# A change to a kernel

A Trainium2 kernel in raw Bass. Each change is traced through the code before it is run; then its result is given, and at the end why.

## The inputs

From the reference program:

~~~python
kernel_name = 'mk_conv_preact_d2_conv_nhwc128_r2_2c2d84'
~~~

The reference program's inputs, by name, type and shape:

~~~text
x: float32 [1, 256, 256, 64]
L0_conv_mask: float32 [1, 256, 256]
L0_conv_ln_in_w: float32 [64]
L0_conv_ln_in_b: float32 [64]
L0_conv_w_ap: float32 [64, 64]
L0_conv_b_ap: float32 [64]
L0_conv_w_ag: float32 [64, 64]
L0_conv_b_ag: float32 [64]
L0_conv_w_bp: float32 [64, 64]
L0_conv_b_bp: float32 [64]
L0_conv_w_bg: float32 [64, 64]
L0_conv_b_bg: float32 [64]
L0_conv_w_g: float32 [64, 64]
L0_conv_b_g: float32 [64]
L0_conv_w_z: float32 [64, 64]
L0_conv_b_z: float32 [64]
L0_conv_ln_out_w: float32 [64]
L0_conv_ln_out_b: float32 [64]
L1_conv_alpha_in: float32 [1]
L1_conv_beta_in: float32 [1]
L1_conv_W_la: float32 [64, 64]
L1_conv_b_la: float32 [64]
L1_conv_W_ga: float32 [64, 64]
L1_conv_b_ga: float32 [64]
L1_conv_W_lb: float32 [64, 64]
L1_conv_b_lb: float32 [64]
L1_conv_W_gb: float32 [64, 64]
L1_conv_b_gb: float32 [64]
L1_conv_alpha_o: float32 [1]
L1_conv_beta_o: float32 [1]
L1_conv_W_go: float32 [64, 64]
L1_conv_b_go: float32 [64]
L1_conv_W_lo: float32 [64, 64]
L1_conv_b_lo: float32 [64]
~~~

## The kernel

This version passes the check below. Parts that the changes do not touch are left out, as marked.

~~~python
import numpy as np
from contextlib import ExitStack
import concourse.bass as bass
from concourse import mybir
ROWS = 256
COLS = 256
CH = 64
P = 128
ROW = 2 * CH
GR = 4
NG = ROWS // GR
BANK = 512
CHUNK = 16
NQ = CH // CHUNK
LOAD_ROWS = 16
LOAD_SLOTS = 4
# ... lines 17 to 21 left out
HG = HR // GR
HS = 4
AHEAD = 4
PR1 = 16
# ... lines 26 to 34 stand in the diff
AP = 2
W_G = NQ * QW
# ... lines 37 to 41 left out
UB = 8
SPLIT_ROWS = ((0, 2, 4, 6), (0, 2, 3, 5, 7))
EPS = 1e-5
Z_SCALE = 2.0 ** 8
# ... lines 46 to 56 stand in the diff
    i32 = mybir.dt.int32
    ALU = mybir.AluOpType
    ACT = mybir.ActivationFunctionType
    ds = bass.ds
    x_tok = x[0].rearrange("r (p q) c -> p r (q c)", q=2)
# ... lines 62 to 67 stand in the diff
        def sb(name, cols, dt=f32):
            return ctx.enter_context(nc.sbuf_tensor(name, [P, cols], dt))
        def sem(name):
            return ctx.enter_context(nc.semaphore(name))
        XT_ALL = sb("XT_ALL", NG * BANK)
        XT = XT_ALL[:, :].rearrange("p (r n) -> p r n", n=P)
        halves = XT_ALL[:, :].bitcast(f16)
        AB = sb("AB", 2 * 2 * CHUNK * ROWS)
        CF = sb("CF", C_N)
# ... lines 77 to 79 left out
        ONES3 = sb("ONES3", P, bf16)
        MS = sb("MS", 2 * BANK)
        S1 = sb("S1", BANK)
        WK = sb("WK", 8 * BANK)
        BIASR = sb("BIASR", W_G, bf16)
        REC = sb("REC", 6 * NG)
        rows_tmp = sb("rows_tmp", 2 * ROWS // 4)
        VEC = sb("VEC", V_N)
        T = sb("T", 36)
        table_tmp = sb("table_tmp", 12)
        PS = ctx.enter_context(nc.psum_tensor("PS", [P, 8, BANK], f32))
        w_hi, w_lo = (EFF[:, 0:E_Z].bitcast(f16)[:, i * E_Z:(i + 1) * E_Z] for i in range(2))
        def half(g, i):
            return halves[:, ds(g * (2 * BANK) + i * BANK, BANK)]
# ... lines 94 to 102 left out
        ones = CF[:, C_ONES:C_ONES + P]
        bias_all = RAW[:, 0:W_Z]
        shift_all = EFF[:, E_Z:E_N]
        xs = AB[:, 0:LOAD_SLOTS * LOAD_ROWS * ROW].rearrange("p (s r m) -> p s r m", s=LOAD_SLOTS, m=ROW)
        at = LOAD_SLOTS * LOAD_ROWS * ROW
        def part(n):
# ... lines 109 to 122 stand in the diff
        lnb_all = part(P)
        diag = part(P)
        out_sq = part(P)
        assert at <= 2 * 2 * CHUNK * ROWS
# ... lines 127 to 129 left out
        kt = AB[:, 0:PS1 * PR1 * P].rearrange("p (s n) -> p s n", s=PS1)
        ob = AB[:, PS1 * PR1 * P:2 * PS1 * PR1 * P].rearrange("p (s n) -> p s n", s=PS1)
# ... lines 132 to 137 stand in the diff
        pn = WK[:, 0:2 * BANK].rearrange("p (s r m) -> p s r m", s=2, m=ROW)
        pt = WK[:, 6 * BANK:8 * BANK].rearrange("p (s n) -> p s n", s=2)
        sg = [WK[:, 4 * BANK:5 * BANK], WK[:, 5 * BANK:6 * BANK], MS[:, 0:BANK], MS[:, BANK:2 * BANK]]
# ... lines 141 to 147 stand in the diff
        ident_in = sem("ident_in")
        mask_in = sem("mask_in")
# ... lines 150 to 153 left out
        tr_done = sem("tr_done")
        xt_ready = sem("xt_ready")
        bn_done = sem("bn_done")
# ... lines 157 to 163 stand in the diff
        var_ready = sem("var_ready")
        std_ready = sem("std_ready")
        norm_ready = sem("norm_ready")
        folded = sem("folded")
        hi_done = sem("hi_done")
        lo_done = sem("lo_done")
        lo_done_v = sem("lo_done_v")
# ... lines 171 to 174 left out
        weights_ready = sem("weights_ready")
        mm1_done = sem("mm1_done")
# ... lines 177 to 184 stand in the diff
        msk_done = sem("msk_done")
        msk_done_v = sem("msk_done_v")
# ... lines 187 to 211 left out
        z_done = sem("z_done")
        y_done = sem("y_done")
# ... lines 214 to 220 stand in the diff
                body(i)
            with eng.Fori(peeled, n if last is None else n - 1) as i:
                body(i)
            if last is not None:
# ... lines 225 to 233 stand in the diff
            v = u % 4
            fours = n4 + u // 4
            if v in MASKS_V:
                return msk_done_v, fours * len(MASKS_V) + MASKS_V.index(v) + 1
            return msk_done, fours * MASKS_P + sum(w not in MASKS_V for w in range(v + 1))
        def mask_tile(eng, n4, u):
            rows = maskT[:, :, ds(n4 * (4 * PR) + u * PR, PR)]
            return eng.tensor_tensor(ab[:, :, :, ds(n4 * (4 * PR) + u * PR, PR)], sig[:, u],
                                     rows.unsqueeze(2).to_broadcast([P, 2, 2 * CHUNK, PR]), ALU.mult)
        def reached(eng, semaphore, value):
            if not isinstance(value, int) or value > 0:
                eng.wait_ge(semaphore, value)
        @block.sync
        def _(sp):
            def load_x(row, s):
                for h in range(2):
                    sp.dma_start(xs[:, s, h * LOAD_ROWS // 2:(h + 1) * LOAD_ROWS // 2, :],
                                 x_tok[:, ds(row + h * LOAD_ROWS // 2, LOAD_ROWS // 2), :]).then_inc(xs_in[s], 16)
            sp.dma_start(CF[:, :], consts).then_inc(ident_in, 16)
            load_x(0 * LOAD_ROWS, 0)
            load_x(1 * LOAD_ROWS, 1)
            sp.dma_start(maskn.rearrange("p (h c) -> p h c", h=2),
                         mask[0].rearrange("(h p) c -> p h c", h=2)).then_inc(mask_in, 16)
            load_x(2 * LOAD_ROWS, 2)
            load_x(3 * LOAD_ROWS, 3)
            with sp.Fori(1, ROWS // LOAD_ROWS // LOAD_SLOTS) as t4:
                for s in range(LOAD_SLOTS):
                    row = sp.snap(t4 * (LOAD_SLOTS * LOAD_ROWS) + s * LOAD_ROWS)
# ... lines 262 to 269 stand in the diff
                    sp.dma_start(RAW[:, :], w1).then_inc(raw1_in, 16)
                def store_pair(q, pair):
                    sp.wait_ge(st_ready, q * CHUNK + (2 * pair + 2 + CH * layer))
# ... lines 273 to 293 left out
                def load_rows(row, s):
                    for h in range(2):
                        sp.dma_start(xb[:, s, h * HR // 2:(h + 1) * HR // 2, :],
                                     x_tok[:, ds(row + h * HR // 2, HR // 2), :]).then_inc(xb_in[s], 16)
# ... lines 298 to 300 left out
                if layer == 1:
# ... lines 302 to 309 left out
                    for s in range(2):
                        sp.wait_ge(p_stored[s], 16 * (CH // 4) * 5)
# ... lines 312 to 343 left out
                with sp.Fori(0, NB // 2 - 1) as b2:
                    for s in range(2):
                        for h in range(2):
                            slot = 2 * s + h
# ... lines 348 to 359 left out
        def _(pe):
            def mm(dst, lhsT, rhs, start=True, stop=True):
                return nc.tensor.matmul(dst, lhsT, rhs, start=start, stop=stop)
            pe.wait_ge(ident_in, 16)
            def transpose_loads(t4):
                for s in range(LOAD_SLOTS):
                    for u in range(LG):
# ... lines 367 to 372 left out
                        last.then_inc(tr_done, 1)
# ... lines 374 to 383 left out
            def small(pairs):
                smalls[0] += 1
                pe.wait_ge(small_in, smalls[0])
                for args in pairs:
                    last = mm(*args)
                last.then_inc(small_out, 1)
# ... lines 390 to 392 left out
            pe.wait_ge(consts_in, 16 * N_CONSTS)
# ... lines 394 to 396 left out
            def fold_weights():
                small([(PS[:, 5, 0:W_G], drop, wW[:, 0:W_G], True, False),
                       (PS[:, 5, 0:W_G], lnb_col, RAW[:, 0:W_G], False, False),
                       (PS[:, 5, 0:W_G], bsel, brow0[0:2, 0:W_G], False, True),
                       (PS[:, 6, 0:P], drop, wW[:, W_G:W_Z], True, False),
                       (PS[:, 6, 0:P], lnb_col, RAW[:, W_G:W_Z], False, False),
                       (PS[:, 6, 0:P], bsel, brow0[0:2, W_G:W_Z], False, True),
                       (PS[:, 6, P:2 * P], cm, wW[:, W_Z:W_N]),
                       (PS[:, 6, 2 * P:3 * P], lnb_all, RAW[:, W_Z:W_N], True, False),
# ... lines 406 to 442 stand in the diff
                    dst = bank[:, r * ROW:(r + 1) * ROW]
                    hi, lo = (half(g, i)[:, r * P:(r + 1) * P] for i in range(2))
                    mm(dst, hi, w_hi[:, ds(column, ROW)], True, False)
                    mm(dst, hi, w_lo[:, ds(column, ROW)], False, False)
                    return mm(dst, lo, w_hi[:, ds(column, ROW)], False, True)
# ... lines 448 to 481 left out
                def project_gate(g):
# ... lines 483 to 486 left out
                    else:
# ... lines 488 to 490 left out
                        mm(bank, hi, half(g, 1), False, True).then_inc(gate1_done, 1)
                def chunk(q):
# ... lines 493 to 506 left out
                    for c in range(CHUNK):
                        reached(pe, free, q * CHUNK + (max(c - 3, 0) + CH * layer))
                        for h in range(2):
                            dst = PS[:, 4 + c % 4, h * ROWS:(h + 1) * ROWS]
# ... lines 511 to 518 left out
                if layer == 1:
# ... lines 520 to 522 left out
                    pe.wait_ge(x1split_done, NG)
                pe.wait_ge(folded, layer + 1)
                if layer == 0:
                    pe.wait_ge(lo_done, AHEAD)
# ... lines 527 to 536 stand in the diff
                        add_bias(0, n, False).then_inc(proj_done[1], 1)
                for q in range(NQ):
                    chunk(q)
                if layer == 1:
                    small([(PS[:, 7, 0:1], ones, T[:, 0:1])])
# ... lines 542 to 544 left out
                    for step in range(NG + 2):
                        g = step
                        if g < NG:
# ... lines 548 to 550 left out
                            mm(PS[:, 4 + g % 2, :], EFF[:, E_Z:E_N],
                               kt[:, g // PG1 % PS1, g % PG1 * BANK:(g % PG1 + 1) * BANK]).then_inc(z1_done, 1)
# ... lines 553 to 567 left out
                for step in range(NG + 3):
# ... lines 569 to 590 left out
                    if 0 <= g < NG:
# ... lines 592 to 596 left out
                        else:
                            pe.wait_ge(sg_done, NG)
# ... lines 599 to 604 left out
                pe.wait_ge(y_done, NG)
                pe.wait_ge(pt_ready, NG)
# ... lines 607 to 613 left out
        def _(act):
            def transposed(t4):
                for g in range(LG * LOAD_SLOTS):
                    n = t4 * (LG * LOAD_SLOTS) + g
                    act.wait_ge(tr_done, n + 1)
                    nc.scalar.activation(XT[:, ds(n * GR, GR), :].rearrange("p r n -> p (r n)"), PS[:, g % 4, :],
                                         ACT.Copy).then_inc(xt_ready, 1)
            transposed(0)
            act.wait_ge(mask_tr, 1)
            nc.scalar.activation(maskT.rearrange("p q r -> p (q r)"), PS[:, 7, :], ACT.Copy).then_inc(mask_ready, 1)
# ... lines 624 to 626 left out
            def load_table(function):
                nc.scalar.activation(table_tmp[:, tables[0]:tables[0] + 1], CF[:, C_ONES:C_ONES + 1], function)
                tables[0] += 1
            def root(n, dst, src, ahead=True):
                if ahead:
                    load_table(ACT.Sqrt)
                act.wait_ge(var_ready, n)
# ... lines 634 to 659 stand in the diff
                    for u in us:
                        n = q * NP + (n8 * UB + u)
                        act.wait_ge(proj_done[layer], n + 1)
                        if layer == 0:
                            done = masks_before(q * (NP // 4) + n8 * (UB // 4) - 1, u)
# ... lines 665 to 670 left out
                def chunk(q, last=False):
# ... lines 672 to 678 left out
                    for c in range(CHUNK):
# ... lines 680 to 687 left out
                        if layer == 1:
                            nc.scalar.activation(st1[:, s, c % 2], PS[:, 4 + c % 4, :], ACT.Identity,
                                                 scale=T[:, 29:30]).then_inc(st_ready, 1)
                        else:
# ... lines 692 to 694 left out
                            nc.scalar.activation(sqp, PS[:, 4 + c % 4, :], ACT.Square).then_inc(sqp_ready, 1)
                gates(0, 0, range(AP))
                rounds(act, chunk, NQ, 1, lambda q: chunk(q, last=True))
                if layer == 1:
                    def gate1_steps(g0, ks, evictions):
                        for k in ks:
# ... lines 701 to 703 left out
                            nc.scalar.activation(gate1[:, k % 4], PS[:, k % 4, :], ACT.Sigmoid,
                                                 bias=T[:, 32:33], scale=T[:, 28:29]).then_inc(gate1_ready, 1)
                            if evictions:
                                evict(g - 4, k - 4)
                    def evict(g, k):
# ... lines 709 to 712 left out
                        nc.scalar.activation(ob[:, s, k % PG1 * BANK:(k % PG1 + 1) * BANK], PS[:, 6 + k % 2, :],
                                             ACT.Copy).then_inc(ob_ready, 1)
# ... lines 715 to 730 left out
                def finish_steps(g0, n_steps, lo):
                    for k in range(n_steps):
                        g = g0 + k
                        if lo[0] <= k < lo[1]:
                            act.wait_ge(tb_done, g + 1)
                            reached(act, z_done, g - 1)
                            nc.scalar.activation(pt[:, k % 2], PS[:, 4 + k % 2, :], ACT.Copy).then_inc(pt_ready, 1)
                            ahead = isinstance(g, int) and g < AHEAD
                            act.wait_ge(g_done, g + 1)
                            reached(act, xadd_done, g - 3)
                            nc.scalar.activation(sg[k % 4], PS[:, k if ahead else k % 2, :], ACT.Sigmoid,
                                                 scale=T[:, 22:23]).then_inc(sg_done, 1)
                        if lo[2] <= k < lo[3]:
                            h = g - 4
                            act.wait_ge(x1tr_done, h + 1)
                            act.wait_ge(bn_done, h + (1 + NG))
# ... lines 747 to 750 left out
                with act.Fori(1, NG // 16) as i:
                    finish_steps(i * 16, 16, (0, 16, 0, 16))
                finish_steps(NG, 4, (0, 0, 0, 4))
                root(NT + 3, T[:, 5:6], T[:, 4:5])
                root(NT + 4, T[:, 17:18], T[:, 16:17], ahead=False)
# ... lines 756 to 770 stand in the diff
                        if u not in MASKS_V:
                            pool.wait_ge(prod_done[0], q * NP + (n4 * 4 + (u + 1)))
                            mask_tile(nc.gpsimd, n4, u).then_inc(msk_done, 1)
            pool.wait_ge(weights_ready, 1)
            def finish_steps(g0, n_steps, lo):
                for k in range(n_steps):
                    g = g0 + k
                    if lo[0] <= k < lo[1]:
# ... lines 779 to 785 left out
                        dst = pn[:, k % 2].rearrange("p r (q c e) -> p q c r e", q=2, e=2)
                        rs = rstd2[:, 1, ds(g * GR, GR)].unsqueeze(1).unsqueeze(3)
                        nc.gpsimd.tensor_tensor(dst[:, 1], src[:, 1, :, u * GR:(u + 1) * GR, :],
                                                rs.to_broadcast([P, CH // 2, GR, 2]), ALU.mult).then_inc(pn_done_p, 1)
                    if lo[2] <= k < lo[3]:
                        h, slot, u = g - 3, (k - 3) // HG % HS, (k - 3) % HG
                        if u == 0:
                            pool.wait_ge(xb_in[slot], g0 * 2 + (32 if k >= 3 else 0))
                        pool.wait_ge(y_done, h + 1)
                        rows = xb[:, slot, u * GR:(u + 1) * GR, :].rearrange("p r m -> p (r m)")
                        nc.gpsimd.tensor_tensor(rows, rows, sg[(k + 1) % 4], ALU.add).then_inc(xadd_done, 1)
# ... lines 797 to 805 left out
            def x1_sum(g, k):
                reached(pool, back_done, g - 3)
                nc.gpsimd.tensor_tensor(x1sum[:, k % 4], half(g, 0), half(g, 1), ALU.add).then_inc(x1sum_done, 1)
# ... lines 809 to 814 left out
        def _(dve):
            steps = [0]
            counts = {"small": 0}
            def step(ins):
                steps[0] += 1
                ins.then_inc(dve_step, 1)
                dve.wait_ge(dve_step, steps[0])
# ... lines 822 to 847 left out
            def largest_weight(meanwhile=lambda: None, with_bias=False):
# ... lines 849 to 854 left out
                V.tensor_scalar(diag, ident, col(20), None, ALU.mult).then_inc(small_in, 1)
# ... lines 856 to 870 left out
            def split_weights(done):
                gates = w_hi[:, E_G:E_Z], w_lo[:, E_G:E_Z], wW[:, W_G:W_Z]
                tiles = [gates]
                for t in range(2):
                    rows = slice(t * CH, (t + 1) * CH)
# ... lines 876 to 878 left out
                for hi, lo, w in tiles:
                    ins = V.tensor_copy(hi, w)
                    ins.then_inc(dve_step, 1)
                steps[0] += len(tiles)
                dve.wait_ge(dve_step, steps[0])
                for hi, lo, w in tiles[:-1]:
                    V.tensor_tensor(lo, w, hi, ALU.subtract).then_inc(dve_step, 1)
# ... lines 886 to 888 left out
                done(V.tensor_tensor(lo, w, hi, ALU.subtract))
            step(V.memset(BROW[:, :], 0.0))
            step(V.memset(EFF[:, :], 0.0))
# ... lines 892 to 898 stand in the diff
                    dve.wait_ge(xt_ready, n + 1)
                    V.bn_stats(REC[:, ds(n * 6, 6)], XT[:, ds(n * GR, GR), :].rearrange("p r n -> p (r n)")
                               ).then_inc(bn_done, 1)
            with dve.Fori(0, ROWS // LOAD_ROWS // LOAD_SLOTS) as t4:
                record(t4)
            dve.wait_ge(bn_done, NG)
            group_norm(1)
            dve.wait_ge(consts_in, 16 * N_CONSTS)
            V.tensor_scalar(cs, NCF[:, L_CM:L_CM + P], col(6), None, ALU.mult).then_inc(small_in, 1)
# ... lines 908 to 914 left out
            V.tensor_scalar(lnb_all, ones, VEC[:, V_OB:V_OB + 1], None, ALU.mult).then_inc(small_in, 1)
# ... lines 916 to 925 left out
            step(V.scalar_tensor_tensor(col(24), PS[:, 7, 2 * P:2 * P + 1], float(CH), col(24), ALU.mult, ALU.add))
            step(V.tensor_copy(col(26), PS[:, 6, 3 * P:3 * P + 1]))
            step(V.scalar_tensor_tensor(col(24), col(26), col(26), col(24), ALU.mult, ALU.add))
            V.tensor_scalar(col(24), col(24), 3.0, 1e-20, ALU.mult, ALU.add).then_inc(bound_ready, 1)
            step(V.tensor_scalar(MS[:, 0:BANK], MS[:, 0:BANK], col(22), None, ALU.mult))
# ... lines 931 to 991 stand in the diff
            step(V.tensor_scalar(col(24), col(24), 2.0, None, ALU.mult))
# ... lines 993 to 999 stand in the diff
                        n = q * NP + (n8 * UB + u)
                        dve.wait_ge(sig_done, n + (1 + NQ * NP * layer))
# ... lines 1002 to 1011 left out
                def chunk(q):
                    with dve.Fori(0, NP // UB) as n8:
                        products(q, n8)
                    for c in range(CHUNK):
                        s = (c // 2) % 2
                        dve.wait_ge(st_ready, q * CHUNK + (c + 1 + CH * layer))
                        if layer == 0:
                            reached(dve, acc_done, q * CHUNK + c)
                            V.tensor_tensor(S1[:, :], S1[:, :], st[:, s, :, c % 2], ALU.add).then_inc(s1_done, 1)
                            dve.wait_ge(sqp_ready, q * CHUNK + (c + 1))
                            dve.wait_ge(s1_done, q * CHUNK + (c + 1))
                            V.tensor_tensor(S2, S2, sqp, ALU.add).then_inc(acc_done, 1)
# ... lines 1024 to 1030 stand in the diff
                    rounds(dve, chunk, NQ, 0)
                dve.wait_ge(acc_done, CH * (layer + 1))
                if layer == 0:
# ... lines 1034 to 1036 left out
                    V.tensor_scalar(var, var, 0.0, EPS, ALU.max, ALU.add).then_inc(var_ready, 1)
                    dve.wait_ge(std_ready, NT + 2)
                    def rstd_rows(i):
                        def rows(tile):
# ... lines 1041 to 1047 left out
                else:
                    V.bn_aggr(T[:, 0:2], REC[:, :]).then_inc(small_in, 1)
# ... lines 1050 to 1052 left out
                    V.scalar_tensor_tensor(col(3), col(7), col(7), col(1), ALU.mult, ALU.add).then_inc(small_in, 1)
                    answer()
                    V.tensor_scalar(col(4), PS[:, 7, 2:3], 1.0 / P, EPS, ALU.mult, ALU.add).then_inc(var_ready, 1)
# ... lines 1056 to 1058 left out
                    V.tensor_tensor(col(8), VEC[:, V_BO:V_BO + 1], col(7), ALU.subtract).then_inc(small_in, 1)
# ... lines 1060 to 1062 left out
                    def outputs(g, k):
                        dve.wait_ge(z1_done, g + 1)
                        dve.wait_ge(gate1_ready, g + 1)
                        V.scalar_tensor_tensor(gate1[:, k % 4], PS[:, 4 + k % 2, :], col(34), gate1[:, k % 4],
                                               ALU.add, ALU.mult).then_inc(y1_done, 1)
                        dve.wait_ge(x1sum_done, g + 1)
                        dve.wait_ge(y1_done, g + 1)
                        V.scalar_tensor_tensor(x1sum[:, k % 4], x1sum[:, k % 4], col(24), gate1[:, k % 4],
                                               ALU.mult, ALU.add).then_inc(o_done, 1)
# ... lines 1072 to 1075 left out
                def finish_steps(g0, n_steps, lo):
                    for k in range(n_steps):
                        g = g0 + k
                        if lo[0] <= k < lo[1]:
# ... lines 1080 to 1084 left out
                            dst = pn[:, k % 2].rearrange("p r (q c e) -> p q c r e", q=2, e=2)
                            tile = src[:, 0, :, u * GR:(u + 1) * GR, :]
                            rs = rstd2[:, 0, ds(g * GR, GR)].unsqueeze(1).unsqueeze(3)
                            ins = V.tensor_tensor(dst[:, 0], tile, rs.to_broadcast([P, CH // 2, GR, 2]), ALU.mult)
# ... lines 1089 to 1114 left out
                if layer == 0:
# ... lines 1116 to 1126 left out
                    V.tensor_scalar(col(16), col(7), -1.0, EPS, ALU.mult, ALU.add).then_inc(var_ready, 1)
# ... lines 1128 to 1134 left out
                    largest_weight(lambda: V.tensor_scalar(shift_all, ones, col(8), None, ALU.mult).then_inc(small_in, 1),
# ... lines 1136 to 1155 left out
def shape_constants():
    k = np.arange(P)
    par, c = k // CH, k % CH
    same = (par[:, None] == par[None, :])
    eye = np.eye(P)
    consts = np.zeros((P, C_N))
    consts[:, C_ID:C_ID + P] = eye
    consts[:, C_GM:C_GM + P] = (c[:, None] // 2 == c[None, :] // 2) / 4
    consts[:, C_ONES:C_ONES + P] = 1
    consts[:, C_E0] = c == 0
    consts[:, C_NE0] = c != 0
    consts[:, C_E1] = c == 1
    consts[:, C_E2] = c == 2
# ... lines 1169 to 1187 stand in the diff
    import ml_dtypes
    a = {k: np.asarray(v) for k, v in inputs.items()}
    def weights(gate_a, gate_b, lin_a, lin_b, gate_o, lin_o):
        four = np.stack([gate_a, gate_b, lin_a, lin_b], 1).reshape(CH, 2, 2, NQ, CHUNK)
# ... lines 1192 to 1204 left out
    names1 = [L1 + n for n in ("W_ga", "W_gb", "W_la", "W_lb", "W_go", "W_lo")]
    bias0 = [L0 + n for n in ("b_ag", "b_bg", "b_ap", "b_bp", "b_g", "b_z")]
# ... lines 1207 to 1213 stand in the diff
        "w0": weights(*(a[n] for n in names0)),
        "w1": weights(*(a[n].T for n in names1)),
        "bias0": biases(*(a[n] for n in bias0)),
        "bias1": biases(*(a[n] for n in bias1)),
# ... lines 1218 to 1224 stand in the diff
    args = [nc.dram_tensor(n, v.shape, mybir.dt.from_np(v.dtype), kind="ExternalInput").ap()
            for n, v in arrays.items()]
    out = nc.dram_tensor("out", (1, ROWS, COLS, CH), mybir.dt.float32, kind="ExternalOutput").ap()
    build(nc, *args, out)
    r = run(nc, [arrays], core_ids=[0])
    return r.results[0]["out"]
~~~

## The check

Each version is built for the chip and then run in the instruction-level simulator with its race detector on. The run must end, and the outputs must be finite and agree with the reference within bounds. A version can fail by a data race, a semaphore race, a deadlock, NaN or inf, wrong values, a read of memory that it has not written, or a refusal by the build. The simulator fills memory that was never written with NaN and refuses most reads of bytes that still belong to an earlier tile. The race detector takes semaphore waits and drains, with what follows from them, as order. Queue order serves between TensorE's matmuls and transposes, except in the row-tile case below; on another engine it does not order a compute instruction's write after an earlier compute instruction's read, whatever the distance. It also counts as data races, when nothing orders them, two engines on one PSUM bank and 32-partition quadrant, reads included; two matmuls from different row tiles of one tiling mode into one bank and quadrant; and two Pool instructions in which different Q7 cores both read or both write the same 16 partitions, the cores being counted from each operand's start partition. A wait on an engine's compute instruction covers its earlier compute instructions. Most reads of SBUF or PSUM bytes last written under another tensor's name are refused, padding included.

## Change 1, to the kernel above

~~~diff
--- before.py
+++ after.py
@@ -26,9 +26,11 @@
 PG1 = PR1 // GR
 PS1 = 4
 NB1 = ROWS // PR1
-SPREAD_LAG = 5
-TG = 16
-NT = NG // TG
+QD = 4
+SIZES = (16, 16, 16, 8, 8)
+STARTS = tuple(sum(SIZES[:t]) for t in range(len(SIZES)))
+NT = len(SIZES)
+TAIL = 12
 QW = 4 * CHUNK
 PR = 2 * GR
 NP = ROWS // PR
@@ -46,11 +48,10 @@
 W_TOP = 2.0 ** 13
 X_TOP = 2.0 ** 15
 BIAS_SHARE = 2.0 ** -20
-SEL = 32 * 2 + 2 + 2 * (TG - 1) + 30
 C_ID, C_GM, C_ONES, C_E0, C_NE0, C_E1, C_E2, C_N = 0, 128, 256, 384, 385, 386, 387, 388
 L_CM, L_DROP, L_SEL, L_ECOL, L_BSEL, L_N = 0, 128, 256, 384, 512, 640
 V_LNW, V_LNB, V_OW, V_OB, V_AI, V_BI, V_AO, V_BO, V_N = range(9)
-def build(nc, x, mask, w0, w1, bias0, bias1, vecs, consts, norm_consts, spread, ones3, out):
+def build(nc, x, mask, w0, w1, bias0, bias1, vecs, consts, norm_consts, ones3, out):
     f32 = mybir.dt.float32
     bf16 = mybir.dt.bfloat16
     f16 = mybir.dt.float16
@@ -62,6 +63,7 @@
     out_tok = out[0].rearrange("r (p q) c -> p r (q c)", q=2)
     p_dram = nc.dram_tensor("p_scratch", [P, CH // 2, 2 * ROWS * 2], f32, kind="Internal").ap()
     k_dram = nc.dram_tensor("k_scratch", [2, CH, ROWS, P], f32, kind="Internal").ap()
+    r_dram = nc.dram_tensor("r_scratch", [QD, 2 * NG // QD, BANK], f32, kind="Internal").ap()
     p_blocks = p_dram.rearrange("p c (q r e) -> p (c q) (r e)", q=2, e=2)
     ctx = ExitStack()
     with ctx:
@@ -109,14 +111,15 @@
             nonlocal at
             at += n
             return AB[:, at - n:at]
-        zn = xs.rearrange("p s r m -> p (s r m)")[:, 0:8 * BANK].rearrange("p (s n) -> p s n", s=8)
+        flat = xs.rearrange("p s r m -> p (s r m)")
+        zn = flat[:, 0:4 * BANK].rearrange("p (s n) -> p s n", s=4)
+        sq = flat[:, 4 * BANK:8 * BANK].rearrange("p (s n) -> p s n", s=4)
         NCF = part(L_N)
         maskn = part(2 * COLS)
         brow0 = part(W_N)
-        spread_sb = part(TG * P // 2).bitcast(bf16)
-        sq = part(2 * BANK).rearrange("p (s n) -> p s n", s=2)
+        rb_ab = flat[:, 8 * BANK:16 * BANK].rearrange("p (s n) -> p s n", s=2)
         ve, sd, rt, tmp = (part(BANK) for _ in range(4))
-        parts3 = part(BANK // 2).bitcast(bf16)
+        spare_bf = part(P // 2).bitcast(bf16)
         cs = part(P)
         wW = part(W_N)
         lnb_col = part(P)
@@ -132,6 +135,9 @@
         gate1 = WK[:, 0:4 * BANK].rearrange("p (s n) -> p s n", s=4)
         x1sum = WK[:, 4 * BANK:8 * BANK].rearrange("p (s n) -> p s n", s=4)
         st1 = WK[:, 4 * BANK:8 * BANK].rearrange("p (s e n) -> p s e n", s=2, e=2)
+        rb_wk = WK[:, :].rearrange("p (s n) -> p s n", s=2)
+        def scale_quad(k):
+            return rb_wk[:, k % 4] if k % 4 < 2 else rb_ab[:, k % 4 - 2]
         sig = WK[:, 0:4 * BANK].rearrange("p (s q k r) -> p s q k r", s=4, q=2, r=PR)
         st = WK[:, 4 * BANK:8 * BANK].rearrange("p (s n e) -> p s n e", s=2, e=2)
         sqp = WK[:, 2 * BANK:3 * BANK]
@@ -141,7 +147,7 @@
         maskT = MS[:, 0:BANK].rearrange("p (q r) -> p q r", q=2)
         S2 = MS[:, BANK:2 * BANK]
         brow1 = MS[:, 0:W_N]
-        spare, spare_bf = rows_tmp[:, :], WK[:, 8 * BANK - P // 2:8 * BANK].bitcast(bf16)
+        spare = rows_tmp[:, :]
         bias_rest, bias_sum = WK[:, 4 * BANK:4 * BANK + W_G], WK[:, 5 * BANK:5 * BANK + W_G]
         bias_part = WK[:, 6 * BANK:6 * BANK + W_G // 2].bitcast(bf16)
         rstd2 = S1[:, :].rearrange("p (q r) -> p q r", q=2)
@@ -157,7 +163,6 @@
         mask_tr = sem("mask_tr")
         mask_ready = sem("mask_ready")
         dve_step = sem("dve_step")
-        dve_chain = sem("dve_chain")
         s1_done = sem("s1_done")
         small_in = sem("small_in")
         small_out = sem("small_out")
@@ -177,8 +182,11 @@
         zc_done = sem("zc_done")
         sq_ready = sem("sq_ready")
         mm2_done = sem("mm2_done")
-        rb_ready = sem("rb_ready")
-        bc_done = sem("bc_done")
+        rows_ready = sem("rows_ready")
+        rows_stored = sem("rows_stored")
+        rb_set = sem("rb_set")
+        rb_in = [sem(f"rb_in{s}") for s in range(4)]
+        hi_done_a = sem("hi_done_a")
         zn_done = sem("zn_done")
         proj_done = [sem(f"proj_done{layer}") for layer in range(2)]
         sig_done = sem("sig_done")
@@ -214,7 +222,7 @@
         xadd_done = sem("xadd_done")
         x1tr_done = sem("x1tr_done")
         x1t_ready = sem("x1t_ready")
-        N_CONSTS = 6
+        N_CONSTS = 5
         block = ctx.enter_context(nc.Block())
         def rounds(eng, body, n, peeled, last=None, done=0):
             for i in range(done, peeled):
@@ -225,9 +233,11 @@
                 last(n - 1)
         def new_x_bank(g):
             return g % 2 + (0 if isinstance(g, int) and g >= NG - 2 else 2)
-        LOWS_V = [u for u in range(TG) if u % 3 == 1]
-        def low_count(u):
-            return NG - TG + sum(v not in LOWS_V for v in range(u + 1))
+        LOWS_V = [n for n in range(NG - TAIL, NG) if n % 3 == 1]
+        def low_done(n):
+            if n in LOWS_V:
+                return lo_done_v, LOWS_V.index(n) + 1
+            return lo_done, n + 1 - sum(m <= n for m in LOWS_V)
         MASKS_V = (1,)
         MASKS_P = 4 - len(MASKS_V)
         def masks_before(n4, u):
@@ -262,8 +272,28 @@
                     sp.wait_ge(tr_done, t4 * (LG * LOAD_SLOTS) + LG * (s + 1 - LOAD_SLOTS))
                     load_x(row, s)
             for dst, src in ((NCF, norm_consts), (VEC[:, :], vecs), (RAW[:, :], w0),
-                             (brow0[0:2, :], bias0), (spread_sb, spread), (ONES3[:, :], ones3)):
+                             (brow0[0:2, :], bias0), (ONES3[:, :], ones3)):
                 sp.dma_start(dst, src).then_inc(consts_in, 16)
+            def store_rows(t):
+                sp.wait_ge(rows_ready, t + 1)
+                k0, k1 = STARTS[t] // QD, (STARTS[t] + SIZES[t]) // QD
+                for j in range(QD):
+                    sp.dma_start(r_dram[j, 2 * k0:2 * k1, :], rt[32 * j:32 * j + 2 * (k1 - k0), :]
+                                 ).then_inc(rows_stored, 16)
+            def load_scales(t):
+                sp.wait_ge(rows_stored, 16 * QD * (t + 1))
+                for k in range(STARTS[t] // QD, (STARTS[t] + SIZES[t]) // QD):
+                    if k < 4:
+                        sp.wait_ge(rb_set, 4)
+                    else:
+                        sp.wait_ge(zn_done, QD * (k - 3))
+                    for q in range(2):
+                        rows = r_dram[:, 2 * k + q, :].unsqueeze(0).to_broadcast([CH - 1, QD, BANK])
+                        dst = scale_quad(k)[q * CH + 1:(q + 1) * CH, :].rearrange("p (j n) -> p j n", j=QD)
+                        sp.dma_start(dst, rows).then_inc(rb_in[k % 4], 16)
+            for t in range(NT):
+                store_rows(t)
+                load_scales(t)
             for layer in range(2):
                 if layer == 0:
                     sp.wait_ge(small_out, 4)
@@ -406,37 +436,30 @@
                        (PS[:, 6, 2 * P:3 * P], ones[0:2, :], brow0[0:2, W_Z:W_N], False, True),
                        (PS[:, 6, 3 * P:3 * P + 1], RAW[:, W_Z:W_N], VEC[:, V_OB:V_OB + 1], True, False),
                        (PS[:, 6, 3 * P:3 * P + 1], brow0[0:2, W_Z:W_N], ones[0:2, 0:1], False, True)])
-            def spread_rstd(t, u):
-                if u == 0:
-                    pe.wait_ge(rb_ready, t + 1)
-                reached(pe, zn_done, t * TG + max(u - 1, 0))
-                mm(PS[:, 5 + u % 2, :], spread_sb[:, u * P:(u + 1) * P], parts3).then_inc(bc_done, 1)
-            def round_(t):
-                spread = 0
-                for u in range(TG + 1):
-                    if u < TG:
-                        reached(pe, sq_ready, t * TG + (u - 3))
-                        mm(PS[:, u % 4, :], cs, XT[:, ds(t * (TG * GR) + u * GR, GR), :].rearrange("p r n -> p (r n)")
-                           ).then_inc(mm1_done, 1)
-                    if u >= 1:
-                        v = u - 1
-                        pe.wait_ge(sq_ready, t * TG + (v + 1))
-                        if v == 0:
-                            reached(pe, var_ready, t + 1)
-                        s0 = L_SEL + 30 - 2 * v
-                        mm(PS[0:96, 4, :], NCF[:, s0:s0 + 96], sq[:, v % 2], v == 0, v == TG - 1).then_inc(mm2_done, 1)
-                    if isinstance(t, int) and t == 0:
-                        if u == SPREAD_LAG:
-                            fold_weights()
-                        if u == 2 * SPREAD_LAG:
-                            small([(PS[:, 7, P:2 * P], ones, diag),
-                                   (PS[:, 7, 2 * P:2 * P + 1], out_sq, ones[:, 0:1])])
-                    elif SPREAD_LAG <= u < TG:
-                        for _ in range(1 if (u - SPREAD_LAG) % 2 or u == TG - 1 else 2):
-                            spread_rstd(t - 1, spread)
-                            spread += 1
-                assert spread in (0, TG)
-            rounds(pe, round_, NT, 2)
+            def centre(n):
+                reached(pe, sq_ready, n - 3)
+                mm(PS[:, n % 4, :], cs, XT[:, n * GR:(n + 1) * GR, :].rearrange("p r n -> p (r n)")).then_inc(mm1_done, 1)
+            def variances(t, a):
+                if a == 0 and t == 1:
+                    pe.wait_ge(folded, 1)
+                elif a == 0 and t > 1:
+                    pe.wait_ge(var_ready, t)
+                s0 = L_SEL + 30 - 2 * a
+                for j in range(QD):
+                    n = STARTS[t] + QD * a + j
+                    pe.wait_ge(sq_ready, n + 1)
+                    nc.tensor.matmul(PS[32 * j:32 * j + 32, 4 + t % 2, :], NCF[:, s0:s0 + 32], sq[:, n % 4],
+                                     start=a == 0, stop=a == SIZES[t] // QD - 1).then_inc(mm2_done, 1)
+            quads = [(t, a) for t in range(NT) for a in range(SIZES[t] // QD)]
+            for k, (t, a) in enumerate(quads):
+                for j in range(QD):
+                    centre(QD * k + j)
+                if k == 1:
+                    fold_weights()
+                if k == 2:
+                    small([(PS[:, 7, P:2 * P], ones, diag),
+                           (PS[:, 7, 2 * P:2 * P + 1], out_sq, ones[:, 0:1])])
+                variances(t, a)
             for layer in range(2):
                 free = sqp_ready if layer == 0 else st_ready
                 def rows_times(bank, g, r, column):
@@ -527,10 +550,8 @@
                 for n in range(AP):
                     project(0, n, bias=False)
                 if layer == 0:
-                    for u in range(TG):
-                        spread_rstd(NT - 1, u)
-                    pe.wait_ge(lo_done, low_count(TG - 1))
-                    pe.wait_ge(lo_done_v, len(LOWS_V))
+                    for n in (NG - 2, NG - 1):
+                        pe.wait_ge(*low_done(n))
                 else:
                     pe.wait_ge(biases_ready, 1)
                     for n in range(AP):
@@ -634,26 +655,28 @@
                 nc.scalar.activation(dst, src, ACT.Sqrt).then_inc(std_ready, 1)
             root(1, T[:, 5:6], T[:, 4:5])
             act.wait_ge(norm_ready, 1)
-            def centred(t, last=False):
-                for u in range(TG):
-                    n = t * TG + u
+            def centred(t):
+                for u in range(SIZES[t]):
+                    n = STARTS[t] + u
                     act.wait_ge(mm1_done, n + 1)
-                    nc.scalar.activation(XT[:, ds(n * GR, GR), :].rearrange("p r n -> p (r n)"), PS[:, u % 4, :],
+                    nc.scalar.activation(XT[:, n * GR:(n + 1) * GR, :].rearrange("p r n -> p (r n)"), PS[:, n % 4, :],
                                          ACT.Identity, bias=T[:, 15:16], scale=CF[:, C_NE0:C_NE0 + 1]
                                          ).then_inc(zc_done, 1)
-                    reached(act, mm2_done, n - 1)
-                    nc.scalar.activation(sq[:, u % 2], PS[:, u % 4, :], ACT.Square, bias=T[:, 14:15]
+                    reached(act, mm2_done, n - 3)
+                    nc.scalar.activation(sq[:, n % 4], PS[:, n % 4, :], ACT.Square, bias=T[:, 14:15]
                                          ).then_inc(sq_ready, 1)
-                if isinstance(t, int) and t == 0:
+                if t == 0:
                     act.wait_ge(bound_ready, 1)
                     nc.scalar.activation(T[:, 23:24], T[:, 24:25], ACT.Sqrt).then_inc(bound_root, 1)
-                root(t + 2, sd[0:96, :], ve[0:96, :], ahead=last)
-            rounds(act, centred, NT, 1, lambda t: centred(t, last=True))
+                act.wait_ge(var_ready, t + 2)
+                nc.scalar.activation(sd, ve, ACT.Sqrt, scale=1.0 / Z_SCALE ** 2).then_inc(std_ready, 1)
+            load_table(ACT.Sqrt)
+            for t in range(NT):
+                centred(t)
             load_table(ACT.Sigmoid)
-            for u in range(TG):
-                n = NG - TG + u
+            for n in range(NG - TAIL, NG):
                 act.wait_ge(zn_done, n + 1)
-                nc.scalar.activation(half(n, 0), zn[:, u % 8], ACT.Copy).then_inc(hi_done, 1)
+                nc.scalar.activation(half(n, 0), zn[:, n % 4], ACT.Copy).then_inc(hi_done_a, 1)
             for layer in range(2):
                 base = NQ * NG * layer
                 def gates(q, n8, us):
@@ -756,15 +779,21 @@
                 load_table(ACT.Sigmoid)
         @block.gpsimd
         def _(pool):
-            def low(n, u):
-                pool.wait_ge(hi_done, n + 1)
-                nc.gpsimd.tensor_tensor(half(n, 1), zn[:, u % 8], half(n, 0), ALU.subtract).then_inc(lo_done, 1)
-            with pool.Fori(0, (NG - TG) // 8) as t:
-                for u in range(8):
-                    low(t * 8 + u, u)
-            for u in range(TG):
-                if u not in LOWS_V:
-                    low(NG - TG + u, u)
+            def low(n, slot):
+                nc.gpsimd.tensor_tensor(half(n, 1), zn[:, slot], half(n, 0), ALU.subtract).then_inc(lo_done, 1)
+            for tile in (rb_wk, rb_ab):
+                for q in range(2):
+                    if tile is rb_ab and q == 0:
+                        pool.wait_ge(tr_done, NG)
+                    nc.gpsimd.memset(tile[q * CH:q * CH + 1, :, :], Z_SCALE).then_inc(rb_set, 1)
+            with pool.Fori(0, (NG - TAIL) // 4) as t:
+                for u in range(4):
+                    pool.wait_ge(hi_done, t * 4 + (u + 1))
+                    low(t * 4 + u, u)
+            for n in range(NG - TAIL, NG):
+                if n not in LOWS_V:
+                    pool.wait_ge(hi_done_a, n + 1 - (NG - TAIL))
+                    low(n, n % 4)
             with pool.Fori(0, NQ) as q:
                 with pool.Fori(0, NP // 4) as n4:
                     for u in range(4):
@@ -892,7 +921,6 @@
             step(V.memset(S1[:, :], 0.0))
             step(V.memset(S2, 0.0))
             step(V.memset(col(30), 0.0))
-            step(V.memset(parts3[96:P, :], 1.0))
             def record(t4):
                 for g in range(LG * LOAD_SLOTS):
                     n = t4 * (LG * LOAD_SLOTS) + g
@@ -931,61 +959,35 @@
             step(V.tensor_scalar(w_all, w_all, col(21), W_TOP, ALU.mult, ALU.mult))
             split_weights(step)
             split3(BROW[:, :], PS[:, 6, 2 * P:3 * P], lambda ins: final(ins, folded, 1))
-            def normalise(t, last=False):
-                dve.wait_ge(mm2_done, t * TG + TG)
-                V.tensor_scalar(ve[0:96, :], PS[0:96, 4, :], EPS, None, ALU.add).then_inc(var_ready, 1)
+            def row_scales(t):
+                dve.wait_ge(mm2_done, STARTS[t] + SIZES[t])
+                V.tensor_scalar(ve, PS[:, 4 + t % 2, :], EPS, None, ALU.add).then_inc(var_ready, 1)
                 dve.wait_ge(std_ready, t + 2)
-                r, w = rt[0:96, :], tmp[0:96, :]
-                chain(t, V.reciprocal(r, sd[0:96, :]))
-                chain(t, V.scalar_tensor_tensor(w, r, -0.5, r, ALU.mult, ALU.mult))
-                chain(t, V.tensor_tensor(w, w, ve[0:96, :], ALU.mult))
-                chain(t, V.scalar_tensor_tensor(r, w, 1.5, r, ALU.add, ALU.mult))
-                reached(dve, bc_done, t * TG)
-                chain(t, V.tensor_copy(parts3[0:96, :], r))
-                chain(t, V.tensor_tensor(r, r, parts3[0:96, :], ALU.subtract))
-                chain(t, V.tensor_copy(parts3[32:64, :], r[32:64, :]))
-                chain(t, V.tensor_copy(parts3[64:96, :], r[64:96, :]))
-                chain(t, V.tensor_tensor(r[64:96, :], r[64:96, :], parts3[64:96, :], ALU.subtract))
-                V.tensor_copy(parts3[64:96, :], r[64:96, :]).then_inc(rb_ready, 1)
-                for u in range(TG):
-                    n = t * TG + u
-                    dve.wait_ge(bc_done, n + 1)
-                    if last and u >= 8:
-                        if u - 8 in LOWS_V:
-                            dve.wait_ge(lo_done_v, LOWS_V.index(u - 8) + 1)
-                        else:
-                            dve.wait_ge(lo_done, low_count(u - 8))
-                    else:
-                        reached(dve, lo_done, n - 7)
-                    V.tensor_tensor(zn[:, u % 8], XT[:, ds(n * GR, GR), :].rearrange("p r n -> p (r n)"),
-                                    PS[:, 5 + u % 2, :], ALU.mult).then_inc(zn_done, 1)
-                    if not last:
-                        if u > 0:
-                            high(n - 1, (u - 1) % 8)
-                    elif u - 2 in LOWS_V:
-                        low(u - 2)
-                if not last:
-                    high(t * TG + TG - 1, (TG - 1) % 8)
-                else:
-                    assert LOWS_V[-1] < TG - 2
-            def low(u):
-                n = NG - TG + u
-                dve.wait_ge(hi_done, n + 1)
-                V.tensor_tensor(half(n, 1), zn[:, u % 8], half(n, 0), ALU.subtract).then_inc(lo_done_v, 1)
-            def high(n, slot):
+                reached(dve, rows_stored, 16 * QD * t)
+                step(V.reciprocal(rt, sd))
+                step(V.scalar_tensor_tensor(tmp, rt, -0.5 / Z_SCALE ** 2, rt, ALU.mult, ALU.mult))
+                step(V.tensor_tensor(tmp, tmp, ve, ALU.mult))
+                V.scalar_tensor_tensor(rt, tmp, 1.5, rt, ALU.add, ALU.mult).then_inc(rows_ready, 1)
+            def normalise(n):
+                k = n // QD
+                if n % QD == 0:
+                    dve.wait_ge(rb_in[k % 4], 32 * (k // 4 + 1))
+                if n >= 4:
+                    dve.wait_ge(*low_done(n - 4))
+                dve.wait_ge(zc_done, n + 1)
+                V.tensor_tensor(zn[:, n % 4], XT[:, n * GR:(n + 1) * GR, :].rearrange("p r n -> p (r n)"),
+                                scale_quad(k)[:, n % QD * BANK:(n % QD + 1) * BANK], ALU.mult).then_inc(zn_done, 1)
+                if 0 < n <= NG - TAIL:
+                    high(n - 1)
+                if n - 2 in LOWS_V:
+                    low(n - 2)
+            def high(n):
                 dve.wait_ge(zn_done, n + 1)
-                V.tensor_copy(half(n, 0), zn[:, slot]).then_inc(hi_done, 1)
-            CHAIN = 9
-            made = [0]
-            def chain(t, ins):
-                made[0] += 1
-                ins.then_inc(dve_chain, 1)
-                dve.wait_ge(dve_chain, t * CHAIN + made[0])
-            def normalise_round(t, last=False):
-                made[0] = 0
-                normalise(t, last)
-                assert made[0] == CHAIN
-            normalise_round(0)
+                V.tensor_tensor(half(n, 0), zn[:, n % 4], zn[:, n % 4], ALU.max).then_inc(hi_done, 1)
+            def low(n):
+                dve.wait_ge(hi_done_a, n + 1 - (NG - TAIL))
+                V.tensor_tensor(half(n, 1), zn[:, n % 4], half(n, 0), ALU.subtract).then_inc(lo_done_v, 1)
+            row_scales(0)
             dve.wait_ge(bound_root, 1)
             step(V.tensor_scalar(col(26), col(23), 1.0 / X_TOP, None, ALU.mult))
             step(power_of_two(col(24), col(26)))
@@ -993,7 +995,13 @@
             step(V.reciprocal(col(26), col(24)))
             step(V.tensor_scalar(col(26), col(26), 1.25, None, ALU.mult))
             step(power_of_two(col(25), col(26)))
-            rounds(dve, normalise_round, NT, 1, lambda t: normalise_round(t, last=True), done=1)
+            for t in range(1, NT):
+                for n in range(max(STARTS[t - 1] - QD, 0), STARTS[t] - QD):
+                    normalise(n)
+                row_scales(t)
+            for n in range(STARTS[NT - 1] - QD, NG):
+                normalise(n)
+            assert LOWS_V[-1] < NG - 2
             for layer in range(2):
                 def products(q, n8):
                     for u in range(UB):
@@ -1024,7 +1032,8 @@
                         else:
                             V.bn_stats(REC[:, ds((q * CHUNK + c) * 6, 6)], st1[:, s, c % 2]).then_inc(acc_done, 1)
                 if layer == 0:
-                    dve.wait_ge(lo_done, low_count(TG - 1))
+                    for n in (NG - 2, NG - 1):
+                        dve.wait_ge(*low_done(n))
                     dve.wait_ge(lo_done_v, len(LOWS_V))
                     rounds(dve, chunk, NQ, 1)
                 else:
@@ -1169,19 +1178,12 @@
     norm = np.zeros((P, L_N))
     norm[:, L_CM:L_CM + P] = eye - same / CH
     norm[:, L_DROP:L_DROP + P] = (eye - (same & (c[:, None] == 0))) * (c[None, :] != 0)
-    for part in range(3):
-        norm[k, L_SEL + 30 + 32 * part + par] = 1 / CH
+    norm[k, L_SEL + 30 + par] = 1 / CH
     norm[k, L_ECOL + CH * par] = 1
     norm[0, L_BSEL] = 1
     norm[1, L_BSEL + CH] = 1
-    spread = np.zeros((P, TG, P))
-    for part in range(3):
-        for u in range(TG):
-            for q in range(2):
-                spread[32 * part + 2 * u + q, u, (par == q) & (c != 0)] = Z_SCALE
-    spread[96, :, c == 0] = Z_SCALE
     ones3 = np.ones((P, P))
-    return consts, norm, spread.reshape(P, TG * P), ones3
+    return consts, norm, ones3
 def kernel(**inputs):
     import concourse.bacc as bacc
     from concourse.bass_utils import run_bass_kernel_spmd as run
@@ -1207,7 +1209,7 @@
     bias1 = [L1 + n for n in ("b_ga", "b_gb", "b_la", "b_lb", "b_go", "b_lo")]
     vecs = [np.concatenate([a[L0 + n]] * 2) for n in ("ln_in_w", "ln_in_b", "ln_out_w", "ln_out_b")]
     vecs += [np.repeat(a[L1 + n], P) for n in ("alpha_in", "beta_in", "alpha_o", "beta_o")]
-    consts, norm, spread, ones3 = shape_constants()
+    consts, norm, ones3 = shape_constants()
     arrays = {
         "x": np.ascontiguousarray(a["x"]),
         "mask": np.ascontiguousarray(a[L0 + "mask"]),
@@ -1218,7 +1220,6 @@
         "vecs": np.ascontiguousarray(np.stack(vecs, 1)),
         "consts": consts.astype(np.float32),
         "norm_consts": norm.astype(np.float32),
-        "spread": spread.astype(ml_dtypes.bfloat16),
         "ones3": ones3.astype(ml_dtypes.bfloat16),
     }
     nc = bacc.Bacc("TRN2", target_bir_lowering=False, num_devices=1, dynamic_dma_scratch_size=64)
~~~

### Trace

1. Hunks, in order.
 - Constants: QD=4, SIZES, STARTS=(0,16,32,48,56), NT 4→5, TAIL=12. SEL and the `spread` input go.
 - `r_scratch` in DRAM is added. `zn` 8→4 slots, `sq` 2→4 slots, and `rb_ab` all lie in `flat` (the xs part of AB). `spare_bf` moves from WK to AB. `rb_wk` covers all of WK.
 - Semaphores: `dve_chain`, `rb_ready`, `bc_done` go; `rows_ready`, `rows_stored`, `rb_set`, `rb_in[4]`, `hi_done_a` come. N_CONSTS 6→5.
 - `low_done` replaces `low_count`.
 - SP: `store_rows`, `load_scales`.
 - PE: `centre`, `variances` into banks 4 and 5 by quadrant; the spread matmuls go.
 - PE, before layer 0's chunks: waits on `low_done(62)`, `low_done(63)`; the `lo_done_v` wait goes.
 - ACT: `centred` unrolled, scaled Sqrt, tail highs on `hi_done_a`.
 - Pool: memsets of partitions 0 and 64, then lows.
 - DVE: `row_scales`, `normalise`, `high`, `low`, and waits before the layers.
 - Host constants follow.

2. Space and extents. xs is 4·16·128 = 8192 columns = 16 BANK. zn takes 0–4, sq 4–8, rb_ab 8–16 BANK: exact and disjoint. The parts lose spread (1024), sq (1024) and parts3 (256) and gain 64, so AB's assert still holds. rb_wk is 2·2048 = 8 BANK, all of WK. N_CONSTS: the list has NCF, VEC, RAW, brow0, ONES3, which is five.

3. Variance layout. `norm[k, L_SEL + 30 + par]` seen through `s0 = L_SEL + 30 - 2 * a` lands in column 2a+par. For a=3 the window is columns 280..311 of NCF, in range. Group n=STARTS+4a+j goes to PSUM row 32j+2a+par. The store copies rows 32j..32j+8 (or +4) to `r_dram[j, 2*k0:2*k1]`, so `r_dram[j, 2k+q]` belongs to group 4k+j and half q. The load reads `r_dram[:, 2k+q]` broadcast to 63 partitions, [63,4,512], into [63,4,512]; column block j is used for n%4=j. Matches.

4. Is a matmul with M=32 at partitions 32, 64, 96 legal, and do its groups spoil each other? The Trainium skill's TensorE page gives column positions 0/32/64/96 set by the output's start partition. Its PSUM page says `first_mm` clears only the bank and the quadrants written, so four open groups in one bank but different quadrants are independent. All rows use K=128, so there are no different row tiles. All 128 rows of the bank get written (zeros elsewhere), so the full-height `ve` read is defined and EPS keeps it positive.

5. Bank reuse. Round 0 uses bank 4, round 1 bank 5, round 2 bank 4. fold_weights writes bank 5 at k=1; round 1 waits `folded` 1, which DVE raises after its fold work. Round 2 waits var_ready 2; group_norm gave 1 and `row_scales(0)` gives 2 on the read of bank 4. Round 4 waits 4 = row_scales(2). Round 0 dropped its var_ready wait, but its `sq_ready` wait follows ACT's `norm_ready` wait, after group_norm. Chunk writes to banks 4–7 follow `low_done(63)`, hence zn_done 64, hence row_scales(4).

6. PE/ACT ring. centre(n) waits sq_ready n-3, freeing bank n%4 (both ACT reads precede it). ACT waits mm2_done n-3 before sq[n%4]. For quad k, centre 4k+3 needs sq of 4k-1, which needs mm2_done 4k-4, from quad k-2. No cycle. At k=1 the fold needs only DVE's small_in, which does not wait on mm2_done before `row_scales(0)`.

7. Round order on DVE and SP: can it lock? Normalise runs 0–11, row_scales(1), 12–27, row_scales(2), 28–43, row_scales(3), 44–51, row_scales(4), 52–63. Load of quad 7 (round 1) waits zn_done 16, reached in 12–15, which need quad 3 from round 0. Quad 12 (48–51) is of round 3, stored after row_scales(3). The last waits zn_done QD·12=48 for quad 15: met in 44–51. ACT's std for round t follows var_ready t+2, given before DVE waits std_ready t+2. No cycle.

8. DMA semaphores. rows_stored: four stores of 16 per round, SP waits 64(t+1) before the next store, so only the full sum meets it. rb_in[k%4] gets 32 per quad, the next load into that slot follows zn_done of quad k, and DVE waits 32(k//4+1). rt is rewritten after rows_stored 64t. sd, ve and tmp are covered by std_ready, var_ready and the steps.

9. Arithmetic. sd = sqrt(ve)/Z, rt = Z/sqrt(ve), tmp = -0.5/Z²·rt² = -0.5/ve, times ve is -0.5, and (1.5-0.5)·rt keeps Z·rstd. The old spread constant carried Z_SCALE too. Channel 0 comes from the memsets of partitions 0 and 64, also Z_SCALE.

10. Who orders the memsets? SP waits rb_set 4 before quads 0–3, and DVE follows through rb_in. rb_ab's memsets wait tr_done 64, after the last read of xs. Do the partition-64 memsets (core 0 counted from the start) clash with the lows' core 4? The first low waits hi_done, which descends from rb_set 4, so they are ordered. Other early users of WK: spare_bf was moved out; bias_rest, bias_sum and bias_part appear to serve layer 1's biases, since layer 0 folds its bias into channel 0. Their uses are left out.

11. zn and the tail. LOWS_V = 52, 55, 58, 61. normalise(56) waits lo_done_v 1; low(52) was issued at n=54. n=59 needs low(55), issued at 57. low(61) is issued at n=63, and the assert 61<62 holds. high covers 0..51 on DVE, matching Pool's 13·4 groups; ACT covers 52..63, and hi_done_a n-51 matches. Pool's count at 63 is 64-4=60. ACT's tail starts after row_scales(4) has been served, and normalise(56) is the first to depend on it: no cycle.

12. Does PE read half(61,1) before DVE's low(61)? PE waits lo_done 59 and 60 only. Pool's low(63) follows zn_done 64, raised before low(61) is issued, so these waits do not cover it. low(58) is covered, being earlier on DVE than the last zn. Group 61 is first read by projection n=30. DVE waits `lo_done_v` 4 before any product; ACT's sig slots are reused only after `masks_before`, behind prod_done. A projection can likely run only a few tiles ahead of products, and n=30 comes far behind the first. The exact bank wait of the projection is left out; this rests on it. The first two projections read groups 0–3, under lo_done 4.

13. Reuse for layer 0: ACT's sig over rb_wk follows its zn_done 64 wait. DVE's ab over zn, rb_ab and rt follows `low_done(63)` and lo_done_v. std_ready and var_ready continue at NT+2=7 after 1+5=6. The part offsets moved, and layer 1 reuses wW and diag in AB; xb's and some other AB views' lines are left out.

14. Weighing. No counter or slot fails in the printed lines. The riskiest new access is PE's read of half(61,1) without its own lo_done_v wait; DVE's `dve.wait_ge(lo_done_v, len(LOWS_V))` ahead of products closes it through the projection's reuse waits. A race there, or through a hidden user of WK or the shifted AB parts, is the residual risk. A pass is expected.

Verdict before the run: it passes the check (chance of passing: 75 in 100).

### Result

The version passed the check. It also gave the right result on a Trainium2 chip.

## Why change 1 passed

A near version failed with a data race:

~~~text
RaceCondition: Single-core race (core 0)
WRITE(WK) without proper synchronization with prior op WRITE(WK) which is Pool instruction #5, but this WRITE is only synchronized with Pool instructions through #4.
Prior Instruction I-17447 :  PL Memset out=[dt.float32@WK_set:[[4096, 1], [1, 4096]]] mode=Const constant=1132462080  update:S[rb_set]++1
Current Instruction I-18465 : DVE TensorCopy wait:S[dve_step]>=39 out=[dt.bfloat16@WK_set+8064:[[8192, 128], [1, 128]]] in=[dt.float32@PS_set+3328:[[4096, 128], [1, 128]]]  update:S[dve_step]++1
~~~

From that version to this one:

~~~diff
--- before.py
+++ after.py
@@ -120,4 +120,5 @@
         rb_ab = flat[:, 8 * BANK:16 * BANK].rearrange("p (s n) -> p s n", s=2)
         ve, sd, rt, tmp = (part(BANK) for _ in range(4))
+        spare_bf = part(P // 2).bitcast(bf16)
         cs = part(P)
         wW = part(W_N)
@@ -147,5 +148,5 @@
         S2 = MS[:, BANK:2 * BANK]
         brow1 = MS[:, 0:W_N]
-        spare, spare_bf = rows_tmp[:, :], WK[:, 8 * BANK - P // 2:8 * BANK].bitcast(bf16)
+        spare = rows_tmp[:, :]
         bias_rest, bias_sum = WK[:, 4 * BANK:4 * BANK + W_G], WK[:, 5 * BANK:5 * BANK + W_G]
         bias_part = WK[:, 6 * BANK:6 * BANK + W_G // 2].bitcast(bf16)
@@ -163,5 +164,4 @@
         mask_ready = sem("mask_ready")
         dve_step = sem("dve_step")
-        dve_chain = sem("dve_chain")
         s1_done = sem("s1_done")
         small_in = sem("small_in")
~~~

The fragile place is all of `WK`. The change makes it a scale buffer, and Pool fills partitions 0 and 64 early with `nc.gpsimd.memset(tile[q * CH:q * CH + 1, :, :], Z_SCALE)`. That memset has no wait before it for `rb_wk`. Any DVE scratch still in `WK` and used before DVE's first `rb_in` wait would meet it unordered.

The line that keeps this right is `spare_bf = part(P // 2).bitcast(bf16)`, which gives the scratch its own piece of `AB`.

The near version kept `spare_bf` in the last 64 columns of `WK`. Its message names the pair: the memset of partition 0 over 4096 columns (constant 1132462080 is 256.0, `Z_SCALE`) and a DVE copy to bf16 offset 8064, which is 2·(8·512 − 64). The copy's source, `PS_set+3328`, is `PS[:, 6, 2 * P:3 * P]`, the operand of `split3(BROW[:, :], ...)`. The body of `split3` is left out, so its use of `spare_bf` is likely rather than seen. DVE has no wait on `rb_set` before that copy; its first order behind the memsets comes later, through `rb_in` in `normalise`.

The kernel before the change could keep the scratch in `WK` because no printed Pool memset touched it. The deciding rule, from the message, is that two engines' writes to the same bytes need a semaphore order.

The trace in hindsight. Step 10 decided it: it asked who else uses `WK` early and noted "spare_bf was moved out", the exact pair of the near failure. Step 14 ranks another access as riskiest.

Step 11 is false in "normalise(56) is the first to depend on it": `low(52)`, called from `normalise(54)`, already executes `dve.wait_ge(hi_done_a, n + 1 - (NG - TAIL))`, with value 1. The absence of a cycle still holds, since ACT's tail needs only `row_scales(4)` and `zn_done`.

Step 10 guessed that the bias views serve layer 1. Step 12 rested on the projection's left-out bank wait, and step 13 on left-out `AB` views. The pass settles these for the simulator's run; the chip's result was right as well.

To carry over. When a change turns a whole buffer into the target of an early, unwaited write by another engine, list every remaining view of that buffer, small scratch aliases included, and find the wait that orders each one or move it out.
